# A change to a kernel

A Trainium2 kernel in raw Bass. Each change is traced through the code before it is run; then its result is given, and at the end why.

## The inputs

From the reference program:

~~~python
kernel_name = 'mk_adj_preln_d2_adj_r2_2c888b'
_drawn_inputs = setup_inputs
def setup_inputs(seed: int=0):
    np.random.seed(seed)
    _w = jnp.asarray
    def _rec_inputs():
        import jax
        import jax.numpy as jnp
        _gk = jax.random.key(seed)
        x = -0.001003 + 1 * jax.random.normal(jax.random.fold_in(_gk, 1), (6144, 128), jnp.float32)
        _a = jax.random.bernoulli(jax.random.fold_in(_gk, 2), 0.000325521, (6144, 6144))
        adj = _a.astype(jnp.int32)
        return (x, adj)
    x, adj = _rec_inputs()
    def _L0_gnn_setup():
        import jax, jax.numpy as jnp
        import numpy as np
        M = 6144
        N = 6144
        D = 128
        TEMPERATURE = 0.07
        NEG_PAD = jnp.float32(-2 ** 32 + 1)
        key = jax.random.key(seed)
        k1, k2, k3, k4 = jax.random.split(key, 4)
        xx_anchor = jax.random.normal(k1, (M, D), dtype=jnp.float32)
        inp = jax.random.normal(k2, (N, D), dtype=jnp.float32)
        adj = (jax.random.uniform(k3, (M, N)) < 0.002).astype(jnp.int32)
        limit = jnp.sqrt(6.0 / (D + D)).astype(jnp.float32)
        weight = jax.random.uniform(k4, (D, D), minval=-limit, maxval=limit, dtype=jnp.float32)
        return {'xx_anchor': xx_anchor, 'input': inp, 'adj': adj, 'weight': weight}
    _L0_gnn_all = _L0_gnn_setup()
    _L0_gnn_in = {k: v for k, v in _L0_gnn_all.items() if k in ('input', 'weight')}
    del _L0_gnn_all
    def _L1_gnn_setup():
        import jax, jax.numpy as jnp
        import numpy as np
        N = 4096
        IN = 128
        OUT = 128
        THR = 0.0001
        ALPHA = 0.2
        NEG = -1000000000.0
        key = jax.random.key(seed)
        k1, k2, k3, k4 = jax.random.split(key, 4)
        inp = jax.random.normal(k1, (N, IN), jnp.float32)
        W = jax.random.normal(k2, (IN, OUT), jnp.float32) * (1.414 * np.sqrt(2.0 / (IN + OUT)))
        a = jax.random.normal(k3, (2 * OUT, 1), jnp.float32) * (1.414 * np.sqrt(2.0 / (2 * OUT + 1)))
        adj = jax.random.randint(k4, (N, N), 0, 2, jnp.int32)
        return {'input': inp, 'W': W, 'a': a, 'adj': adj, 'M': N}
    _L1_gnn_all = _L1_gnn_setup()
    _L1_gnn_in = {k: v for k, v in _L1_gnn_all.items() if k in ('W', 'a')}
    del _L1_gnn_all
    return {'x': x, 'adj': adj, 'L0_gnn_input': _L0_gnn_in['input'], 'L0_gnn_weight': _L0_gnn_in['weight'], 'L1_gnn_W': _L1_gnn_in['W'], 'L1_gnn_a': _L1_gnn_in['a']}
def setup_inputs(seed=0):
    import zlib
    import numpy as np
    out = dict(_drawn_inputs(seed))
    spreads = {}
    factors = {}
    for name, (base, spread) in spreads.items():
        noise = np.random.default_rng([zlib.crc32(name.encode()), seed]).standard_normal(out[name].shape)
        drawn = base * np.exp(spread * noise) if base else spread * noise
        out[name] = jnp.asarray(drawn.astype(out[name].dtype))
    for name, factor in factors.items():
        out[name] = (out[name] * factor).astype(out[name].dtype)
    return out
~~~

## The kernel

This version passes the check below. Parts that the changes do not touch are left out, as marked.

~~~python
import concourse.bass as bass
from concourse import mybir
import itertools
from contextlib import ExitStack
F32 = mybir.dt.float32
BF16 = mybir.dt.bfloat16
I32 = mybir.dt.int32
U32 = mybir.dt.uint32
U8 = mybir.dt.uint8
F8 = mybir.dt.float8e4
ALU = mybir.AluOpType
ACT = mybir.ActivationFunctionType
AX = mybir.AxisListType.X
P = 128
# ... lines 15 to 36 left out
def rsqrt(nc, link, y, var, tmp, half):
    link(nc.vector.tensor_scalar(half, var, 0.5, None, ALU.mult))
    link(nc.vector.tensor_scalar(y.bitcast(I32), var.bitcast(I32), -0.5, RSQRT_SEED, ALU.mult, ALU.add))
    for _ in range(4):
        link(nc.vector.tensor_tensor(tmp, y, y, ALU.mult))
        link(nc.vector.tensor_tensor(tmp, tmp, half, ALU.mult))
        link(nc.vector.tensor_scalar(tmp, tmp, -1.0, 1.5, ALU.mult, ALU.add))
        link(nc.vector.tensor_tensor(y, y, tmp, ALU.mult))
def dense_path(nc, x, adj, inp, w0, w1, a, out):
    N, D = x.shape
    T = N // P
    C = 512
    NC = N // C
# ... lines 50 to 54 left out
    with ExitStack() as ctx:
        def sb(name, shape, dt=F32):
            return ctx.enter_context(nc.sbuf_tensor("d_" + name, shape, dt))
# ... lines 58 to 62 left out
        keys_t = sb("keys_t", [P, N])
        col_valid = sb("col_valid", [P, N], U8)
        adj_sb = sb("adj", [P, N], I32)
        mask = sb("mask", [P, N], U8)
        scores = sb("scores", [P, N])
# ... lines 68 to 131 left out
        def layer_norm_relu(link, xt):
            link(nc.vector.bn_stats(stats[:], xt))
            link(nc.vector.bn_aggr(mv[:], stats[:]))
            link(nc.vector.tensor_scalar(mv[:, 1:2], mv[:, 1:2], EPS, None, ALU.add))
# ... lines 136 to 138 left out
        with nc.Block() as block:
# ... lines 140 to 155 left out
            def _(act):
                with act.Fori(0, T) as t:
                    act.wait_ge(key_turned, t + 2)
                    nc.scalar.copy(keys_t[:, bass.ds(t * P, P)], tp_ps[0][:, 0:P]).then_inc(key_kept, 1)
        def attention(layer):
# ... lines 161 to 170 left out
            with nc.Block() as block:
                @block.sync
                def _(sp):
                    sp.sem_inc(adj_used, 1)
                    with sp.Fori(0, T) as t:
                        sp.wait_ge(adj_used, t + 1)
                        sp.dma_start(adj_sb[:], adj[bass.ds(t * P, P), :]).then_inc(adj_loaded, 16)
# ... lines 178 to 187 left out
                def _(dve):
                    link = Chain(dve, chain)
                    with dve.Fori(0, T) as t:
# ... lines 191 to 201 left out
                        for c in range(NC):
# ... lines 203 to 207 left out
                            else:
                                s_new = leak[:, c % 2, :]
                                link(nc.vector.tensor_scalar(s_new, keys_t[:, cs], src_now[:], None, ALU.add)
                                     if c else nc.vector.tensor_copy(src_now[:], src_all[:, bass.ds(t, 1)]))
                                if c == 0:
                                    link(nc.vector.tensor_scalar(s_new, keys_t[:, cs], src_now[:], None, ALU.add))
# ... lines 214 to 236 left out
                        if layer == 0:
                            link(nc.vector.scalar_tensor_tensor(xt, out_ps[:, 0:D], recip[:], xt, ALU.mult, ALU.add))
                        else:
                            link(nc.vector.scalar_tensor_tensor(z[:], out_ps[:, 0:D], factor[:], values[:, t, :],
                                                                ALU.mult, ALU.add))
                            nc.vector.tensor_scalar(zneg[:], z[:], 0.0, None, ALU.min).then_inc(z_r, 1)
                            link(nc.vector.tensor_scalar(z[:], z[:], 0.0, -1.0, ALU.max, ALU.add))
                            dve.wait_ge(e_r, t + 1)
                            link(nc.vector.tensor_tensor(z[:], z[:], zneg[:], ALU.add))
                            link(nc.vector.tensor_tensor(xt, xt, z[:], ALU.add))
# ... lines 247 to 311 left out
        with nc.Block() as block:
            @block.vector
            def _(dve):
                link = Chain(dve, chain)
                with dve.Fori(0, T) as t:
                    layer_norm_relu(link, x_all[:, t, :]).then_inc(hid_r, 1)
                    dve.wait_ge(parts_r, t + 1)
                    link(nc.vector.tensor_scalar(col_valid[:, bass.ds(t * P, P)], out_ps[:, 0:P], 0.0, None,
# ... lines 320 to 340 left out
            def _(act):
                with act.Fori(0, T) as t:
# ... lines 343 to 348 left out
                    nc.scalar.copy(keys_t[:, bass.ds(t * P, P)], sm_ps[:, 0:P]).then_inc(parts_kept, 1)
                    nc.scalar.copy(src_all[:, bass.ds(t, 1)], sm_ps[:, 2 * P:2 * P + 1]).then_inc(parts_kept, 1)
# ... lines 351 to 358 left out
def fast_path(nc, x, adj, inp, w0, w1, a, out, overflow):
    N, D = x.shape
    T = N // P
    B = 4
    SIZES = [B] * (T // B)
    PART = 16
    NB = len(SIZES)
    FROM = [sum(SIZES[:b]) for b in range(NB)]
    FOLD = 512
    BLOCKS = N // FOLD
    G = 3
    THIRD = N // G
    TB = THIRD // FOLD
    RING = 4
# ... lines 373 to 376 left out
    BG = B * G
# ... lines 378 to 380 left out
    REC = D + 3
# ... lines 382 to 385 left out
    PIECES = 3
    RW = PIECES * SLOTS
    GAP = 512.0
    Q = 8
    NQ = T // Q
    QG = Q * G
    PK = 3 * PIECES + 1
    inp_v = inp.rearrange("(p t) d -> p t d", p=P)
    a_v = a.rearrange("(k d) o -> d (k o)", k=2)
    tables = [nc.dram_tensor(f"table{g}", [THIRD, REC], F32, kind="Internal").ap() for g in range(G)]
    def rows_of(tensor, b, start=0):
        t0, size = FROM[b] - start, SIZES[b]
        return tensor[t0 * P:(t0 + size) * P, :].rearrange("(p j) d -> p j d", j=size)
    def table_of(b):
        g = FROM[b] * P // THIRD
        return rows_of(tables[g], b, g * THIRD // P)
    def last_of(g):
        return max(b for b in range(NB) if FROM[b] * P < (g + 1) * THIRD)
    ctx = ExitStack()
    with ctx:
        def sb(name, shape, dt=F32):
            return ctx.enter_context(nc.sbuf_tensor(name, shape, dt))
        def sem(name):
            return ctx.enter_context(nc.semaphore(name))
        def bank(name):
            return ctx.enter_context(nc.psum_tensor(name, [P, 512], F32))
        x_all = sb("x_all", [P, T, D])
        E0 = sb("E0", [P, T, REC])
        arena = sb("arena", [P, 2 * T * REC])
        inp_sb = E0[:].rearrange("p t c -> p (t c)")[:, 0:T * D].rearrange("p (t d) -> p t d", d=D)
        ring = arena[:, 0:RING * THIRD].bitcast(I32).rearrange("p (r c) -> p r c", r=RING)
        sign = arena[:, RING * THIRD:RING * THIRD * 3 // 2].bitcast(BF16).rearrange("p (r c) -> p r c", r=RING)
        E = [E0[:]] + [arena[:, i * T * REC:(i + 1) * T * REC].rearrange("p (t c) -> p t c", c=REC) for i in range(2)]
        X_late = arena[:, T * REC:T * REC + BG * D].rearrange("p (e d) -> p e d", d=D)
        R_all = sb("R_all", [P, T * G, P], F8)
        RT_all = sb("RT_all", [P, T * G, P], F8)
        ohs_all = sb("ohs_all", [P, T * G, SLOTS], BF16)
        idx_all = sb("idx_all", [P, T * G], U32)
        idx_near = sb("idx_near", [P, T, G], U32)
        src_all = sb("src_all", [P, T])
        pen_all = sb("pen_all", [P, T, SLOTS], BF16)
        empty_all = sb("empty_all", [P, T])
        keys = sb("keys", [P, 2, B, QUARTERS, 8], I32)
        cand = sb("cand", [P, B, LEVELS, NKEY])
        lists = sb("lists", [P, B, SLOTS])
        lists3 = sb("lists3", [P, 2, B, G, LP], BF16)
        code_f = sb("code_f", [P, B * NKEY])
        col_i = sb("col_i", [P, B * NKEY], I32)
        col_f = sb("col_f", [P, B * NKEY])
        exp_i = sb("exp_i", [P, B * NKEY], I32)
        top_i = sb("top_i", [P, B * NKEY], I32)
        above = sb("above", [P, G, B, SLOTS])
        cum = sb("cum", [P, G + 1, B])
        deg = sb("deg", [P, B, G], BF16)
        over_rest = sb("over_rest", [P, B * NKEY])
        over_key = sb("over_key", [P, B * QUARTERS])
        over_list = sb("over_list", [P, B])
        over_end = sb("over_end", [P, BG])
        over = sb("over", [P, 4])
        over1 = sb("over1", [P, 1])
        below = sb("below", [P, BG, P], BF16)
# ... lines 447 to 452 stand in the diff
        g3 = sb("g3", [P, PIECES, B, D], BF16)
        hx = sb("hx", [P, B, D])
        hx_t = sb("hx_t", [P, B, P])
        hid = sb("hid", [P, B, D])
        hid_t = sb("hid_t", [P, B, P])
        RTp = sb("RTp", [P, BG, P])
        s_e = sb("s_e", [P, 2, BG])
        s_w = sb("s_w", [P, BG])
        s3 = sb("s3", [P, BG, PIECES], BF16)
        pick3 = sb("pick3", [P, BG, PIECES, SLOTS], BF16)
        sc = sb("sc", [P, B, SLOTS])
        ex = sb("ex", [P, B, SLOTS])
        mi = sb("mi", [P, B, 2])
        mi_w = sb("mi_w", [P, B, 2])
        mi3 = sb("mi3", [P, B, PIECES, 2], BF16)
        mie = sb("mie", [P, BG, 2])
        d_e = sb("d_e", [P, BG])
        x_e = sb("x_e", [P, BG])
        p_e = sb("p_e", [P, BG])
        stats = sb("stats", [P, PART, 6])
        mv = sb("mv", [P, B, 2])
        var = sb("var", [P, B])
        rstd = sb("rstd", [P, B])
        shift = sb("shift", [P, B])
        half_var = sb("half_var", [P, B])
        newton = sb("newton", [P, B])
        mv_x = sb("mv_x", [P, PART, 2])
        var_x = sb("var_x", [P, PART])
        half_x = sb("half_x", [P, PART])
        newton_x = sb("newton_x", [P, PART])
        rstd_x = sb("rstd_x", [P, T])
        shift_x = sb("shift_x", [P, T])
        hs = sb("hs", [P, 2, B, REC])
        hs_b = hs[:].rearrange("p q b c -> p (q b c)").bitcast(BF16).rearrange("p (q b c) -> p q b c", q=2, b=B)
        cap = sb("cap", [P, B])
        dst_w = sb("dst_w", [P, B])
        ident = sb("ident", [P, P])
        step_of = sb("step_of", [P, P], BF16)
        ones = sb("ones", [P, P])
        inp_sum = sb("inp_sum", [P, D])
        tri_lt = sb("tri_lt", [P, P], BF16)
        tri_le = sb("tri_le", [P, P], BF16)
        bits = sb("bits", [P, BLOCKS, P], BF16)
        key_one = sb("key_one", [P, P], BF16)
        key_add = sb("key_add", [P, FOLD], BF16)
        iota_b = sb("iota_b", [P, P], BF16)
        slot_of = sb("slot_of", [P, BG, SLOTS], BF16)
        half_c = sb("half_c", [P, 1])
        zero_c = sb("zero_c", [P, 1])
        mean_b = sb("mean_b", [P, D])
        w_sb = sb("w_sb", [P, 2, D])
        w1_t = sb("w1_t", [P, P])
        w1_s = sb("w1_s", [P, 3])
        a_sb = sb("a_sb", [P, 3])
        K = [bank("K0"), bank("K1")]
        SA, SB = bank("SA"), bank("SB")
        G0, G1 = bank("G0"), bank("G1")
        W0, W1 = bank("W0"), bank("W1")
        def spread_bank(t):
            return [G0, G1, W0, G0][t]
        def one_hot_bank(k):
            return [G1, G0][k % 2]
        adj_loaded = [sem(f"adj_loaded{i}") for i in range(RING)]
        x_loaded, w_loaded, inp_loaded = sem("x_loaded"), sem("w_loaded"), sem("inp_loaded")
# ... lines 517 to 536 left out
        E_r = [[sem(f"E{g}_r{i}") for i in range(NQ)] for g in range(G)]
# ... lines 538 to 541 left out
        def tiles(b):
            return bass.ds(FROM[b], SIZES[b])
        def edges(b):
            return bass.ds(FROM[b] * G, SIZES[b] * G)
# ... lines 546 to 548 left out
        def x_of(b):
            return X_late if b == NB - 1 else X[:, b % 2]
# ... lines 551 to 558 left out
        X_flat = X[:].rearrange("p q e d -> p (q e d)")
        def late(start):
            return X_flat[:, start:start + B * D].rearrange("p (b d) -> p b d", d=D)
        RTp2 = [RTp[:], X_flat[:, 0:BG * P].rearrange("p (e r) -> p e r", r=P)]
        z = [late(BG * P), late(BG * P + B * D)]
        zr = [late(BG * P + 2 * B * D), hid[:]]
# ... lines 565 to 586 left out
        def rows4(j):
            return bass.ds(j * B, B)
        def rows8(i):
            return bass.ds(i * Q, Q)
        def edges8(i):
            return bass.ds(i * QG, QG)
        with nc.Block() as block:
            @block.sync
            def _(sp):
                def store(b):
                    sp.wait_ge(rec_r, b + 1)
                    sp.dma_start(table_of(b), hs[:, b % 2, 0:SIZES[b], :]).then_inc(table_stored[b % 2], 16)
                for n in range(NB):
                    for u in range(SIZES[n]):
                        for third in range(G):
                            load = (FROM[n] + u) * G + third
                            wait(sp, signed, load - RING + 1)
                            sp.dma_start(ring[:, load % RING, :],
                                         rows_of(adj, n)[:, u, third * THIRD:(third + 1) * THIRD]
                                         ).then_inc(adj_loaded[load % RING], 16)
                            if load == RING - 1:
                                sp.dma_start(w_sb[:, 0, :], w0).then_inc(w_loaded, 16)
                                sp.dma_start(w_sb[:, 1, :], w1).then_inc(w_loaded, 16)
                                sp.dma_start(a_sb[:, 0:2], a_v, allow_slow_non_contiguous=True).then_inc(w_loaded, 16)
                                full = (NB - 2) * B
                                sp.dma_start(x_all[:, 0:full, :].rearrange("p (b j) d -> p b j d", j=B),
                                             x[0:full * P, :].rearrange("(b p j) d -> p b j d", p=P, j=B)
                                             ).then_inc(x_loaded, 16)
                                for b in (NB - 2, NB - 1):
                                    sp.dma_start(x_all[:, tiles(b), :], rows_of(x, b)).then_inc(x_loaded, 16)
                            if load == 2 * RING - 1:
                                sp.dma_start(inp_sb, inp_v).then_inc(inp_loaded, 16)
                    if n >= 4:
                        store(n - 4)
                for b in range(NB - 4, NB):
                    store(b)
                for q in range(2):
                    sp.wait_ge(table_stored[q], 16 * len(range(q, NB, 2)))
                def own(j):
                    for b in halves(j):
                        at = FROM[b] - j * B
                        sp.dma_start(hs[:, j % 2, at:at + SIZES[b], :], table_of(b)).then_inc(h2_r[j % 2], 16)
                own(0)
                own(1)
                for j in range(T // B):
                    if j + 2 < T // B:
                        sp.wait_ge(z_r, j + 1)
                        own(j + 2)
                    sp.wait_ge(out_r, j + 1)
                    for b in halves(j):
                        sp.dma_start(rows_of(out, b), x_all[:, tiles(b), :]).then_inc(out_stored, 16)
                sp.wait_ge(out_stored, 16 * NB)
            @block.gpsimd
            def _(pool):
                link = Chain(pool, pool_chain)
                pool.memset(half_c[:], -0.5)
                pool.memset(bits[:], 0.0)
                pool.memset(key_one[:], 0.0)
                link(pool.memset(key_add[:], 0.0))
                for b in range(BLOCKS):
                    last = pool.affine_select(out=bits[:, b, :], in_=bits[:, b, :], compare_op=ALU.not_equal,
                                       fill=float(FOLD // 2 << b), base=0, pattern=[[-1, P]], channel_multiplier=1)
                link(last)
                link(pool.memset(key_one[0:1, :], 1.0))
                link(pool.memset(key_one[32:33, :], 1.0))
                link(pool.memset(key_add[0:1, :], float(FOLD // 2 << BLOCKS)))
                pool.iota(key_add[32:33, :], pattern=[[1, FOLD]], base=-(FOLD // 2), channel_multiplier=0,
                          allow_small_or_imprecise_dtypes=True).then_inc(key_const, 1)
                pool.wait_ge(key_const, 1)
                pool.memset(ident[:], 0.0)
                pool.memset(tri_lt[:], 1.0)
                pool.memset(tri_le[:], 1.0)
# ... lines 659 to 664 stand in the diff
                pool.affine_select(out=ident[:], in_=ident[:], compare_op=ALU.not_equal, fill=1.0, base=0,
                                   pattern=[[-1, P]], channel_multiplier=1)
                link(pool.affine_select(out=step_of[:], in_=step_of[:], compare_op=ALU.not_equal, fill=1.0, base=0,
                                        pattern=[[-1, P]], channel_multiplier=1))
                pool.affine_select(out=step_of[:], in_=step_of[:], compare_op=ALU.not_equal, fill=-1.0, base=1,
                                   pattern=[[-1, P]], channel_multiplier=1)
                pool.affine_select(out=tri_lt[:], in_=tri_lt[:], compare_op=ALU.is_gt, fill=0.0, base=0,
                                   pattern=[[1, P]], channel_multiplier=-1)
                pool.affine_select(out=tri_le[:], in_=tri_le[:], compare_op=ALU.is_ge, fill=0.0, base=0,
                                   pattern=[[1, P]], channel_multiplier=-1)
                pool.iota(iota_b[:], pattern=[[1, P]], base=0, channel_multiplier=0,
                          allow_small_or_imprecise_dtypes=True)
                pool.iota(slot_of[:], pattern=[[0, BG], [-1, SLOTS]], base=0, channel_multiplier=1,
                          allow_small_or_imprecise_dtypes=True).then_inc(pool_const, 1)
                pool.wait_ge(pool_const, 1)
                link.reset()
                def neighbours(b, first, last):
                    pool.wait_ge(idx_r, b + 1)
                    if b < NB - 1:
                        wait(pool, att_r, b - 1)
                    for e in range(first, last):
# ... lines 686 to 692 stand in the diff
                        pool.wait_ge(mean_kept, 1)
                    pool.wait_ge(empty_r, b + 1)
                    size = SIZES[b]
                    link(pool.tensor_tensor(mean_w[:, 0:size], mean_b[:].unsqueeze(1).broadcast_to([P, size, D]),
                                            empty_all[:, tiles(b)].unsqueeze(2).broadcast_to([P, size, D]), ALU.mult))
                def add_mean(b):
                    pool.wait_ge(hx_r, b + 1)
                    pool.tensor_tensor(x_all[:, tiles(b), :], x_all[:, tiles(b), :], mean_w[:, 0:SIZES[b]], ALU.add
                                       ).then_inc(mean_added, 1)
                    pool.wait_ge(mean_added, b + 1)
                def pause():
                    for _ in range(2):
                        link(pool.memset(mean_w[:], 0.0))
                def records(g, first, last):
# ... lines 707 to 713 stand in the diff
                def third_stored(g):
                    for q in range(2):
                        pool.wait_ge(table_stored[q], 16 * len(range(q, last_of(g) + 1, 2)))
                EARLY = 8
                for n in range(1, NB):
                    neighbours(n - 1, 0, BG // 2)
                    if n >= 2:
                        scale_mean(n - 2)
                        add_mean(n - 2)
                    neighbours(n - 1, BG // 2, BG)
                    if n == EARLY:
                        pool.wait_ge(inp_summed, 1)
                        third_stored(0)
                    if n >= EARLY:
                        for k in range(3):
                            first = 12 * (n - EARLY) + 4 * k
                            if first + 4 <= FROM[n]:
                                pool.wait_ge(folded, min((FROM[n] + SIZES[n]) * G + 2 * k + 2, T * G))
                                records(0, first, first + 4)
                pool.wait_ge(folded, T * G)
                scale_mean(NB - 2)
                add_mean(NB - 2)
                third_stored(1)
                records(1, 0, 2 * Q)
                neighbours(NB - 1, 0, BG // 2)
                scale_mean(NB - 1)
                add_mean(NB - 1)
                neighbours(NB - 1, BG // 2, BG)
                records(1, 2 * Q, 5 * Q)
                records(0, FROM[NB - 1], T)
                third_stored(2)
                records(2, 0, 2 * Q)
                records(1, 5 * Q, T)
                records(2, 2 * Q, T)
            @block.scalar
            def _(act):
                link = Chain(act, act_chain)
                act.wait_ge(key_const, 1)
                def convert(n, c):
                    load = FROM[n] * G + c
                    act.wait_ge(adj_loaded[load % RING], (load // RING + 1) * 16)
                    wait(act, folded, load - RING + 1)
                    nc.scalar.activation(sign[:, load % RING, :], ring[:, load % RING, :], ACT.Sign, bias=half_c[:],
                                         scale=1.0).then_inc(signed, 1)
                def hidden_x(b):
                    act.wait_ge(ln_x_r, (FROM[b] + SIZES[b] - 1) // PART + 1)
                    wait(act, hx_turned, b)
                    for t in range(SIZES[b]):
                        tile = FROM[b] + t
                        last = nc.scalar.activation(hx[:, t, :], x_all[:, tile, :], ACT.Relu,
                                                    bias=shift_x[:, tile:tile + 1], scale=rstd_x[:, tile:tile + 1])
                    last.then_inc(hx_r, 1)
                def keep_turned_x(b):
                    act.wait_ge(hx_turned, b + 1)
                    wait(act, g_made, b)
                    nc.scalar.copy(hx_t[:, 0:SIZES[b]], cols(W0, b)).then_inc(hx_kept, 1)
                def keep_high(b):
                    act.wait_ge(g_made, b + 1)
                    wait(act, spread_r, FROM[b])
                    nc.scalar.copy(g3[:, 0, 0:SIZES[b]], cols(W0, b)).then_inc(g_high, 1)
                def keep_R(b):
                    for i in range(0, SIZES[b] * G, 4):
                        width = min(4, SIZES[b] * G - i)
                        act.wait_ge(R_made, RPARTS[b] + i // 4 + 1)
                        nc.scalar.copy(R_all[:, bass.ds(FROM[b] * G + i, width), :],
                                       one_hot_bank(i // 4)[:, 0:width * P].rearrange("p (e r) -> p e r", r=P),
                                       saturate=False).then_inc(R_r, 1)
                def keep_RT(b):
                    for i in range(0, SIZES[b] * G, 4):
                        width = min(4, SIZES[b] * G - i)
                        act.wait_ge(RT_made, RPARTS[b] + i // 4 + 1)
                        nc.scalar.copy(RT_all[:, bass.ds(FROM[b] * G + i, width), :],
                                       one_hot_bank(parts_of(b) + i // 4)[:, 0:width * P].rearrange("p (e r) -> p e r", r=P),
                                       saturate=False).then_inc(RT_r, 1)
                def keep_h(b):
                    act.wait_ge(h_r, b + 1)
                    wait(act, table_stored[b % 2], 16 * (b // 2))
                    nc.scalar.copy(hs[:, b % 2, 0:SIZES[b], 0:D], cols(W1, b)).then_inc(h_kept, 1)
                def exponent(b):
                    act.wait_ge(centred, b + 1)
                    nc.scalar.activation(ex[:, 0:SIZES[b]], sc[:, 0:SIZES[b]], ACT.Exp, bias=zero_c[:],
                                         scale=1.0 / TEMPERATURE).then_inc(ex_r, 1)
                def exponent_of_edges(b):
                    act.wait_ge(d_r, b + 1)
                    nc.scalar.activation(x_e[:, 0:SIZES[b] * G], d_e[:, 0:SIZES[b] * G], ACT.Exp, bias=zero_c[:],
                                         scale=1.0 / TEMPERATURE).then_inc(exp_e_r, 1)
                def hidden(b):
                    act.wait_ge(ln_r, b + 1)
                    wait(act, hid_turned, b)
                    for t in range(SIZES[b]):
                        last = nc.scalar.activation(hid[:, t, :], x_all[:, FROM[b] + t, :], ACT.Relu,
                                                    bias=shift[:, t:t + 1], scale=rstd[:, t:t + 1])
                    last.then_inc(hid_r, 1)
                def keep_turned(b):
# ... lines 808 to 810 left out
                for n in range(NB + 5):
# ... lines 812 to 846 left out
                    if n == 1:
                        act.wait_ge(mean_r, 1)
                        nc.scalar.mul(mean_b[:], W1[:, 0:D], 1.0 / N).then_inc(mean_kept, 1)
# ... lines 850 to 870 left out
            def _(dve):
# ... lines 872 to 877 left out
                tt, ts, stt = nc.vector.tensor_tensor, nc.vector.tensor_scalar, nc.vector.scalar_tensor_tensor
# ... lines 879 to 887 left out
                def decode(b):
                    q, size = b % 2, SIZES[b]
                    w = size * NKEY
                    dve.wait_ge(keys_used, FROM[b] + size)
                    kk = keys[:, q, 0:size].rearrange("p b q e -> p (b q e)")
                    copy(code_f[:, 0:w], kk)
                    worst = over_key[:, 0:size * QUARTERS].rearrange("p (b q) -> p b q", q=QUARTERS)
                    tt(worst, worst, keys[:, q, 0:size, :, 7], ALU.max)
                    link(ts(col_i[:, 0:w], kk, FOLD - 1, None, ALU.bitwise_and))
                    link(ts(col_f[:, 0:w], col_i[:, 0:w], float(1 - (BIAS_E + KEY_BITS) * FOLD), None, ALU.add))
                    for level in range(LEVELS):
                        ts(exp_i[:, 0:w], code_f[:, 0:w].bitcast(I32), 23, None, ALU.logical_shift_right)
                        link(ts(top_i[:, 0:w], code_f[:, 0:w].bitcast(I32), 0x7F800000, None, ALU.bitwise_and))
                        stt(cand[:, 0:size, level, :], exp_i[:, 0:w].rearrange("p (b e) -> p b e", b=size), float(FOLD),
                            col_f[:, 0:w].rearrange("p (b e) -> p b e", b=size), ALU.mult, ALU.add)
                        link(tt(code_f[:, 0:w], code_f[:, 0:w], top_i[:, 0:w].bitcast(F32), ALU.subtract))
                    tt(over_rest[:, 0:w], over_rest[:, 0:w], code_f[:, 0:w], ALU.max)
                def list_columns(b):
                    q, size = b % 2, SIZES[b]
                    for t in range(size):
                        last = nc.vector.max(lists[:, t, 0:8], cand[:, t].rearrange("p l e -> p (l e)"))
                    link(last)
                    for t in range(size):
                        last = nc.vector.match_replace(cand[:, t].rearrange("p l e -> p (l e)"), lists[:, t, 0:8],
                                                       cand[:, t].rearrange("p l e -> p (l e)"), -FAR)
                    link(last)
                    for t in range(size):
                        last = nc.vector.max(lists[:, t, 8:16], cand[:, t].rearrange("p l e -> p (l e)"))
                    link(last)
                    for g in range(G):
                        last = ts(above[:, g, 0:size], lists[:, 0:size], float(g * THIRD), None, ALU.is_gt)
                    link(last)
                    link(nc.vector.reduce_sum(cum[:, 0:G, 0:size], above[:, :, 0:size], AX))
                    tt(deg[:, 0:size].rearrange("p b g -> p g b"), cum[:, 0:G, 0:size], cum[:, 1:G + 1, 0:size], ALU.subtract
                       ).then_inc(deg_r, 1)
                def spread_lists(b):
                    q, size = b % 2, SIZES[b]
                    ts(pen_all[:, tiles(b), :], above[:, 0, 0:size], -1.0, FAR, ALU.add, ALU.mult)
                    tt(over_list[:, 0:size], over_list[:, 0:size], lists[:, 0:size, SLOTS - 1], ALU.max)
                    ts(empty_all[:, tiles(b)], cum[:, 0, 0:size], 0.0, None, ALU.is_equal).then_inc(empty_r, 1)
                    per_third = lists[:, 0:size].unsqueeze(2).broadcast_to([P, size, G, SLOTS])
                    link(copy(lists3[:, q, 0:size, :, 0:SLOTS], per_third))
                    link(tt(lists3[:, q, 0:size, :, SLOTS:2 * SLOTS], per_third, lists3[:, q, 0:size, :, 0:SLOTS],
                            ALU.subtract))
                def ends_of_rows(b):
                    q, size = b % 2, SIZES[b]
                    n_e = size * G
                    dve.wait_ge(pref_r, b + 1)
                    tt(below[:, 0:n_e], iota_b[:].unsqueeze(1).broadcast_to([P, n_e, P]),
                       SA[:, BG:BG + n_e].unsqueeze(2).broadcast_to([P, n_e, P]), ALU.is_lt).then_inc(below_r, 1)
                    tt(lists3[:, q, 0:size, :, 2 * SLOTS].rearrange("p b g -> p g b"),
                       SA[:, 0:n_e].rearrange("p (b g) -> p g b", g=G), cum[:, 1:G + 1, 0:size], ALU.subtract)
                    tt(over_end[:, 0:n_e], over_end[:, 0:n_e], SA[:, BG:BG + n_e], ALU.max).then_inc(lists3_r, 1)
                def columns_of_edges(b):
                    size = SIZES[b]
                    n_e = size * G
                    dve.wait_ge(lists_r, b + 1)
                    copy(led[:, 0:n_e], SA[:, 0:n_e * LW].rearrange("p (e c) -> p e c", c=LW)).then_inc(lists_kept, 1)
                    dve.wait_ge(lists_kept, b + 1)
                    link(tt(ohs_all[:, edges(b), :], slot_of[:, 0:n_e],
                            led[:, 0:n_e, 2 * SLOTS:2 * SLOTS + 1].broadcast_to([P, n_e, SLOTS]), ALU.is_equal))
# ... lines 949 to 955 stand in the diff
                    last.then_inc(idx_r, 1)
                def record(b):
                    q, size = b % 2, SIZES[b]
                    dve.wait_ge(h_r, b + 1)
                    part = small_of(b).rearrange("p (b c) -> p b c", c=3)
                    copy(src_all[:, tiles(b)], part[:, :, 0])
                    link(ts(cap[:, 0:size], part[:, :, 2], 0.0, 2 * FAR, ALU.not_equal, ALU.mult))
                    dve.wait_ge(h_kept, b + 1)
                    dst = hs[:, q, 0:size, D + 2]
                    pieces = hs_b[:, q, 0:size]
                    link(stt(dst, cap[:, 0:size], -FAR, part[:, :, 1], ALU.add, ALU.min))
                    link(copy(pieces[:, :, 2 * D], dst))
                    link(tt(dst_w[:, 0:size], dst, pieces[:, :, 2 * D], ALU.subtract))
                    link(copy(pieces[:, :, 2 * D + 1], dst_w[:, 0:size]))
                    tt(pieces[:, :, 2 * D + 2], dst_w[:, 0:size], pieces[:, :, 2 * D + 1], ALU.subtract).then_inc(rec_r, 1)
                def score(b):
                    n_e = SIZES[b] * G
                    dve.wait_ge(X_r[b], n_e * 16)
                    for t in range(SIZES[b]):
                        dve.wait_ge(spread_r, FROM[b] + t + 1)
                        prod = spread_bank(t)[:, 0:G * P].rearrange("p (g d) -> p g d", g=G)
                        link(tt(prod, prod, x_of(b)[:, t * G:(t + 1) * G, :], ALU.mult))
                        last = nc.vector.reduce_sum(s_e[:, b % 2, t * G:(t + 1) * G], prod, AX)
                        last.then_inc(spread_used, 1)
                def pieces_of_scores(b):
                    n_e = SIZES[b] * G
                    s, parts = s_e[:, b % 2, 0:n_e], s3[:, 0:n_e]
                    dve.wait_ge(spread_used, FROM[b] + SIZES[b])
                    link(copy(parts[:, :, 0], s))
                    link(tt(s_w[:, 0:n_e], s, parts[:, :, 0], ALU.subtract))
                    link(copy(parts[:, :, 1], s_w[:, 0:n_e]))
                    link(tt(parts[:, :, 2], s_w[:, 0:n_e], parts[:, :, 1], ALU.subtract))
                    tt(pick3[:, 0:n_e], ohs_all[:, edges(b), :].unsqueeze(2).broadcast_to([P, n_e, PIECES, SLOTS]),
                       parts.unsqueeze(3).broadcast_to([P, n_e, PIECES, SLOTS]), ALU.mult).then_inc(so_r, 1)
                def split_g(b):
                    size = SIZES[b]
                    dve.wait_ge(g_high, b + 1)
                    link(tt(g_r[:, 0:size], cols(W0, b), g3[:, 0, 0:size], ALU.subtract))
                    link(copy(g3[:, 1, 0:size], g_r[:, 0:size]))
                    tt(g3[:, 2, 0:size], g_r[:, 0:size], g3[:, 1, 0:size], ALU.subtract).then_inc(g3_r, 1)
                def centre(b):
                    size = SIZES[b]
                    score_, top = sc[:, 0:size], mi[:, 0:size, 0]
                    dve.wait_ge(rows_r, b + 1)
                    link(nc.vector.reduce_sum(score_, SB[:, 0:size * RW].rearrange("p (b c s) -> p b s c", b=size, c=PIECES), AX))
                    link(tt(score_, score_, pen_all[:, tiles(b), :], ALU.add))
                    link(nc.vector.reduce_max(top, score_, AX))
                    tt(score_, score_, mi[:, 0:size, 0:1].broadcast_to([P, size, SLOTS]), ALU.subtract).then_inc(centred, 1)
                def normalise(b):
                    size = SIZES[b]
                    parts = mi3[:, 0:size]
                    dve.wait_ge(ex_r, b + 1)
                    link(nc.vector.reduce_sum(sm[:, 0:size], ex[:, 0:size], AX))
                    link(nc.vector.reciprocal(mi[:, 0:size, 1], sm[:, 0:size]))
                    link(copy(parts[:, :, 0, :], mi[:, 0:size]))
                    link(tt(mi_w[:, 0:size], mi[:, 0:size], parts[:, :, 0, :], ALU.subtract))
                    link(copy(parts[:, :, 1, :], mi_w[:, 0:size]))
                    tt(parts[:, :, 2, :], mi_w[:, 0:size], parts[:, :, 1, :], ALU.subtract).then_inc(p_r, 1)
                def differences(b):
                    n_e = SIZES[b] * G
                    dve.wait_ge(pe_r, b + 1)
                    link(nc.vector.reduce_sum(
                        mie[:, 0:n_e], SB[:, B * RW:B * RW + n_e * 2 * PIECES].rearrange("p (e c k) -> p e k c", c=PIECES, k=2),
                        AX))
                    tt(d_e[:, 0:n_e], s_e[:, b % 2, 0:n_e], mie[:, 0:n_e, 0], ALU.subtract).then_inc(d_r, 1)
                def shares(b):
                    n_e = SIZES[b] * G
                    dve.wait_ge(exp_e_r, b + 1)
                    link(tt(p_e[:, 0:n_e], x_e[:, 0:n_e], mie[:, 0:n_e, 1], ALU.mult))
                    wait(dve, att_r, b)
                    tt(RTp[:, 0:n_e], RT_all[:, edges(b), :], p_e[:, 0:n_e].unsqueeze(2).broadcast_to([P, n_e, P]), ALU.mult
                       ).then_inc(RTp_r, 1)
                def rsqrt_of(rstd_, var_, half_, newton_):
                    link(ts(rstd_.bitcast(I32), var_.bitcast(I32), -0.5, RSQRT_SEED, ALU.mult, ALU.add))
                    for _ in range(3):
                        link(tt(newton_, rstd_, rstd_, ALU.mult))
                        link(tt(newton_, newton_, half_, ALU.mult))
                        link(stt(rstd_, newton_, 1.5, rstd_, ALU.add, ALU.mult))
                def norms_of_x(k):
                    part = bass.ds(k * PART, PART)
# ... lines 1036 to 1041 left out
                    ts(var_x[:], mv_x[:, :, 1], EPS, None, ALU.add)
                    link(ts(half_x[:], mv_x[:, :, 1], EPS, -0.5, ALU.add, ALU.mult))
                    rsqrt_of(rstd_x[:, part], var_x[:], half_x[:], newton_x[:])
                    stt(shift_x[:, part], mv_x[:, :, 0], -1.0, rstd_x[:, part], ALU.mult, ALU.mult).then_inc(ln_x_r, 1)
                def add_attention(b):
                    dve.wait_ge(mean_added, b + 1)
                    dve.wait_ge(att_r, b + 1)
                    link(tt(x_all[:, tiles(b), :], x_all[:, tiles(b), :], cols(att_of(b), b), ALU.add))
# ... lines 1050 to 1055 left out
                def norms(b):
                    ts(var[:], mv[:, :, 1], EPS, None, ALU.add)
                    link(ts(half_var[:], mv[:, :, 1], EPS, -0.5, ALU.add, ALU.mult))
# ... lines 1059 to 1116 left out
                ts(over[:, 0:1], over[:, 0:1], float(FOLD), None, ALU.is_ge)
                ts(over[:, 1:2], over[:, 1:2], float(FOLD), None, ALU.is_ge)
                ts(over[:, 2:3], over[:, 2:3], 0.0, None, ALU.is_gt)
                link(ts(over[:, 3:4], over[:, 3:4], float(P), None, ALU.is_gt))
# ... lines 1121 to 1123 left out
                def take(i):
                    for g in range(G):
                        dve.wait_ge(E_r[g][i], Q * 16)
                        pieces = E[g][:, rows8(i), D:D + 2].bitcast(BF16)[:, :, 0:PIECES]
# ... lines 1128 to 1132 left out
                def centre2(i):
                    dve.wait_ge(rows2_r, i + 1)
                    link(nc.vector.reduce_sum(sc2, S2[i % 2][:, 0:Q * RW].rearrange("p (t c s) -> p t s c", t=Q, c=PIECES), AX))
                    link(tt(sc2, sc2, src_all[:, rows8(i)].unsqueeze(2).broadcast_to([P, Q, SLOTS]), ALU.add))
                    link(stt(sc2, sc2, ALPHA, sc2, ALU.mult, ALU.max))
                    link(tt(sc2, sc2, pen_all[:, rows8(i), :], ALU.add))
                    copy(pk[:, :, 0], src_all[:, rows8(i)])
                    ts(vm2, sc2, -0.1 * FAR, None, ALU.is_gt)
# ... lines 1141 to 1155 left out
                def differences2(i):
# ... lines 1157 to 1160 left out
                    for g in range(G):
                        last = tt(u_e[:, :, g], E[g][:, rows8(i), D + 2], m[:, :, g, 0], ALU.add)
# ... lines 1163 to 1165 left out
                    ts(u_e, u_e, 0.0, None, ALU.min).then_inc(d2_r, 1)
# ... lines 1167 to 1171 left out
                def shares2(j):
                    wait(dve, att2_r, j - 1)
                    e = bass.ds(j * BG, BG)
                    w = w_e[:, (j % 2) * BG:(j % 2 + 1) * BG]
                    tt(RTp2[j % 2], RT_all[:, e, :], w.unsqueeze(2).broadcast_to([P, BG, P]), ALU.mult).then_inc(RTp2_r, 1)
                def add_own(j):
                    dve.wait_ge(att2_r, j + 1)
                    dve.wait_ge(h2_r[j % 2], 16 * sum(len(halves(k)) for k in range(j % 2, j + 1, 2)))
                    tt(z[j % 2], quads(att2[j % 4]), h2[j % 2], ALU.add).then_inc(z_r, 1)
                def result(j):
                    dve.wait_ge(z_r, j + 1)
                    link(stt(x_all[:, rows4(j), :], z[j % 2], 0.0, x_all[:, rows4(j), :], ALU.max, ALU.add))
                    dve.wait_ge(e_r, j + 1)
                    stt(x_all[:, rows4(j), :], zr[j % 2], -1.0, x_all[:, rows4(j), :], ALU.add, ALU.add).then_inc(out_r, 1)
# ... lines 1186 to 1210 left out
            def _(pe):
                mm, tr = nc.tensor.matmul, nc.tensor.transpose
                pe.wait_ge(key_const, 1)
                def fold(n, c):
# ... lines 1215 to 1222 left out
                    for j in range(TB):
                        last = mm(bank_[:], bits[:, third * TB + j, :], sign[:, load % RING, j * FOLD:(j + 1) * FOLD],
# ... lines 1225 to 1236 left out
                def first_edges(b):
# ... lines 1238 to 1240 left out
                    n_e = SIZES[b] * G
                    rhs = deg[:, 0:SIZES[b]].rearrange("p b g -> p (b g)")
                    mm(SA[:, 0:n_e], tri_lt[:], rhs, start=True, stop=True)
                    mm(SA[:, BG:BG + n_e], tri_le[:], rhs, start=True, stop=True).then_inc(pref_r, 1)
# ... lines 1245 to 1283 left out
                def edge_shares(b):
                    pe.wait_ge(p_r, b + 1)
                    for t in range(SIZES[b]):
                        for g in range(G):
                            e = t * G + g
                            at = B * RW + e * 2 * PIECES
                            last = mm(SB[:, at:at + 2 * PIECES], R_all[:, FROM[b] * G + e, :],
# ... lines 1291 to 1397 left out
                def attend2(j):
                    pe.wait_ge(RTp2_r, j + 1)
                    wait(pe, z_r, j - 3)
                    for t in range(B):
                        for g in range(G):
                            last = mm(att2[j % 4][:, t * D:(t + 1) * D], RTp2[j % 2][:, t * G + g, :],
                                      E[g][:, j * B + t, 0:D], start=(g == 0), stop=(g == G - 1))
# ... lines 1405 to 1436 left out
~~~

## The check

Each version is built for the chip and then run in the instruction-level simulator with its race detector on. The run must end, and the outputs must be finite and agree with the reference within bounds. A version can fail by a data race, a semaphore race, a deadlock, NaN or inf, wrong values, a read of memory that it has not written, or a refusal by the build. The simulator fills memory that was never written with NaN and refuses most reads of bytes that still belong to an earlier tile. The race detector takes semaphore waits and drains, with what follows from them, as order. Queue order serves between TensorE's matmuls and transposes, except in the row-tile case below; on another engine it does not order a compute instruction's write after an earlier compute instruction's read, whatever the distance. It also counts as data races, when nothing orders them, two engines on one PSUM bank and 32-partition quadrant, reads included; two matmuls from different row tiles of one tiling mode into one bank and quadrant; and two Pool instructions in which different Q7 cores both read or both write the same 16 partitions, the cores being counted from each operand's start partition. A wait on an engine's compute instruction covers its earlier compute instructions. Most reads of SBUF or PSUM bytes last written under another tensor's name are refused, padding included.

## Change 1, to the kernel above

~~~diff
--- before.py
+++ after.py
@@ -447,6 +447,7 @@
         led = sb("led", [P, BG, LW])
         pick = sb("pick", [P, BG, 2, SLOTS])
         idx_f = sb("idx_f", [P, BG])
+        no_edge = sb("no_edge", [P, BG])
         X = sb("X", [P, 2, BG, D])
         mean_w = sb("mean_w", [P, B, D])
         g_r = sb("g_r", [P, B, D])
@@ -659,6 +660,9 @@
                 pool.memset(ones[:], 1.0)
                 pool.memset(a_sb[:, 2:3], 1.0)
                 pool.memset(cum[:, G, :], 0.0)
+                pool.memset(X[:], 0.0)
+                pool.memset(E0[:, (T * D) // REC:T, :], 0.0)
+                pool.memset(arena[:, RING * THIRD * 3 // 2:2 * T * REC], 0.0)
                 pool.memset(hs[:], 0.0)
                 pool.memset(step_of[:], 0.0)
                 link(pool.memset(zero_c[:], 0.0))
@@ -686,7 +690,8 @@
                         at = FROM[b] * G + e
                         pool.indirect_dma_start(
                             out=x_of(b)[:, e, :], out_offset=None, in_=inp,
-                            in_offset=bass.IndirectOffsetOnAxis(ap=idx_all[:, at:at + 1], axis=0)
+                            in_offset=bass.IndirectOffsetOnAxis(ap=idx_all[:, at:at + 1], axis=0),
+                            bounds_check=N - 1, oob_is_err=False
                         ).then_inc(X_r[b], 16)
                 def scale_mean(b):
                     if b == 0:
@@ -707,7 +712,8 @@
                     for t in range(first, last):
                         pool.indirect_dma_start(
                             out=E[g][:, t, :], out_offset=None, in_=tables[g],
-                            in_offset=bass.IndirectOffsetOnAxis(ap=idx_near[:, t, g:g + 1], axis=0)
+                            in_offset=bass.IndirectOffsetOnAxis(ap=idx_near[:, t, g:g + 1], axis=0),
+                            bounds_check=THIRD - 1, oob_is_err=False
                         ).then_inc(E_r[g][t // Q], 16)
                         if t % FEW == FEW - 1:
                             pause()
@@ -949,7 +955,9 @@
                     link(tt(pick[:, 0:n_e], ohs_all[:, edges(b), :].unsqueeze(2).broadcast_to([P, n_e, 2, SLOTS]),
                             led[:, 0:n_e, 0:2 * SLOTS].rearrange("p e (c s) -> p e c s", c=2), ALU.mult))
                     link(nc.vector.reduce_sum(idx_f[:, 0:n_e], pick[:, 0:n_e].rearrange("p e c s -> p e (c s)"), AX))
-                    ts(idx_all[:, edges(b)], idx_f[:, 0:n_e], 1.0, -1.0, ALU.max, ALU.add)
+                    link(ts(no_edge[:, 0:n_e], idx_f[:, 0:n_e], 0.0, 2.0 * N, ALU.is_equal, ALU.mult))
+                    link(tt(idx_f[:, 0:n_e], idx_f[:, 0:n_e], no_edge[:, 0:n_e], ALU.add))
+                    ts(idx_all[:, edges(b)], idx_f[:, 0:n_e], -1.0, None, ALU.add)
                     for g in range(G):
                         last = ts(idx_near[:, tiles(b), g], idx_f[:, 0:n_e].rearrange("p (b g) -> p b g", g=G)[:, :, g],
                                   float(g * THIRD + 1), float(-g * THIRD - 1), ALU.max, ALU.add)
~~~

### Trace

1. The hunks, in order.
   - `no_edge`, a new SBUF tensor [128, 12] F32.
   - Three Pool memsets placed before `pool_const`: all of `X`, `E0[:, (T*D)//REC:T, :]`, and the arena from column `RING*THIRD*3//2` up.
   - `bounds_check=N - 1, oob_is_err=False` on the gather into `x_of(b)`.
   - The same on the gather into `E[g]`, with `THIRD - 1`.
   - In `columns_of_edges`, `idx_f` gets 2N added where it is zero, through `no_edge`, and the clamp for `idx_all` is replaced by a plain -1.

2. Constants. N = 6144, D = 128, so T = 48, B = 4, G = 3, BG = 12, THIRD = 2048, REC = 131, RING = 4 and NB = 12. `no_edge` adds 48 bytes per partition before padding, so growth is small. The full sum cannot be formed because some constants are left out.

3. `no_edge` and the index arithmetic. DVE writes `no_edge[:, 0:n_e]` inside `link`, then reads it in the `tt`, also linked. The last `ts` and the three `idx_near` writes read `idx_f` afterwards. For an empty slot, `idx_f` goes 0 -> 12288, and `idx_all` is 12287, above 6143. `idx_near` for g = 0, 1, 2 is 12287, 10239 and 8191, all above 2047. A used slot holds column + 1, so column 0 gives 0 and column 6143 gives 6143. A used slot in third 2 with column 4096 gives 4097 - 4097 = 0. The operands are SBUF tensors of one shape, and `no_edge` is written before it is read under its own name. The arithmetic is sound.

4. `memset(X[:])`. Can it collide with the first gather into `x_of(0)`? The gathers are issued by Pool after `pool.wait_ge(pool_const, 1)`. The increment comes from the `slot_of` iota, later on Pool, and a wait on an engine's compute instruction covers its earlier compute instructions. The gathers are ordered after it.

5. The arena memset. Columns run from 4*2048*3//2 = 12288 to 2*48*131 = 12576. `ring` covers 0..8191 and `sign` covers 8192..12287. `X_late` is columns 6288..7823. None of these reaches 12288, so adjacency loads and sign writes cannot touch the cleared range. `E[2]`, columns 6288..12575, does include it, but its gathers are issued much later by Pool. No overlap with early traffic.

6. The E0 memset. `(T*D)//REC` = 6144//131 = 46, since 46*131 = 6026 and 47*131 = 6157. The memset therefore writes flat columns 6026..6287 of `E0`. Meanwhile `inp_sb = E0[:]...[:, 0:T * D]` covers flat columns 0..6143. The two share columns 6026..6143, 118 floats on every partition. The floor division cut the range one tile too low.

7. Is the load into `inp_sb` ordered against that memset? It is issued by SP: `if load == 2 * RING - 1: sp.dma_start(inp_sb, inp_v)`, at load 7, within n = 0 (loads 0..11). SP's waits before it are `wait(sp, signed, load - RING + 1)`. Loads 0..3 ask for 0 or less: -3, -2, -1 and 0 make no constraint. Loads 4, 5, 6 and 7 ask for 1, 2, 3 and 4. So the DMA leaves once four Sign activations have completed.

8. What do four Sign activations imply about Pool? ScalarE starts with `act.wait_ge(key_const, 1)`. `convert` waits for `adj_loaded[load % RING]` >= 16, and `folded` >= load - RING + 1, which is at most 0 for loads 0..3. So `signed` = 4 implies only `key_const` = 1. On Pool, `key_const` is incremented by the `key_add` iota, then `pool.wait_ge(key_const, 1)` follows, and only then come `ident`, `tri_lt`, `ones`, `cum` and the new memsets. The E0 memset thus lies after the signal and is not covered by it.

9. Could a later signal cover it instead? The one published after these memsets is `pool_const` (and Pool's own chain). SP's printed program has no wait on either before load 7. ScalarE's lines 812 to 846 are left out, so a `pool_const` wait ahead of the fourth conversion cannot be read there; the printed opening waits on `key_const` alone, and a separate early signal exists so that conversions need not wait for the other constants. In the other direction, Pool waits on nothing from `inp_loaded` before its memset. Neither side is ordered: a DMA write and a Pool write to the same SBUF bytes.

10. Consequence. If the memset lands last, 118 columns of `inp_sb` become zero and the input mean that feeds `mean_b` is wrong. If it lands first the values are right, but the pair is still two unordered writes.

11. The remaining gathers. A skipped row leaves the old bytes. For `X`, that is zero on first use and older gathered rows later, all finite. `X_late` holds old `ring` integers 0 or 1, tiny as floats. The Trainium skill does not say how an out-of-range index is treated; the flag's name implies a skipped row with the completion count kept.

12. Stale `E[0]`. For tiles 0..45 a skipped row retains `inp` floats. `take` reads `E[g][:, rows8(i), D:D + 2].bitcast(BF16)[:, :, 0:PIECES]`: elements 0 and 2 are low halves of two floats, arbitrary mantissa bits, and about 1 in 256 has an all-ones exponent. The density 0.000325521 gives about 2 edges a row, so roughly 85 of 128 slots per tile and third are used and some 43 are skipped. Over 46 tiles, that is about 4000 low halves and some 15 Inf or NaN patterns. Multiplying by a zero one-hot would keep NaN. The consuming lines 1128 to 1132 are left out, so this stays a strong suspicion, and it arises long after load 7.

13. Weighing. The unordered E0 pair comes first, near the start, and does not depend on which write wins. The NaN route through stale `E[0]` is later. Steps 3, 4 and 5 close. The forecast is a data race between Pool's E0 memset and the SP load into `inp_sb`.

Verdict before the run: it fails with a data race (chance of passing: 6 in 100).

### Result

The version failed with a data race.

~~~text
RaceCondition: Single-core race (core 0)
WRITE(E0) without proper synchronization with prior op WRITE(E0) which is Pool instruction #33, but this WRITE is only synchronized with Pool instructions through #25. The current op is SDMA packets on HWDGE queue of SP (qSPDynamicHW) engines 0,1,2,3,4,5,6,7,8,9,10,11,12,13,14,15 (#14 on engine 0).
Prior Instruction I-475 :  PL Memset out=[dt.float32@E0_set+6026:[[6288, 128], [1, 262]]] mode=Const constant=0 
Current Instruction I-70 :  SP DMACopy out=[dt.float32@E0_set:[[6288, 128], [1, 6144]]] in=[dt.float32@in_L0_gnn_input_set:[[6144, 128], [1, 6144]]] queue=qSPDynamicHW mode=Copy oob_is_err=True cce_op=AluOpType.bypass single_packet=False ant_dge_precooked=True  update:S[inp_loaded]+=16
~~~

## Trying a fix

Steps 6 to 9 found it: memset I-475 writes E0 columns 6026 to 6287, `inp_sb` load I-70 writes 0 to 6143, and SP knows Pool only through #25, not #33. The clear can follow `inp_summed`. Whole-`E0` clearing also ends step 12's stale halves; `X_late` needs likewise.

~~~diff
--- before.py
+++ after.py
@@ -662,5 +662,4 @@
                 pool.memset(cum[:, G, :], 0.0)
                 pool.memset(X[:], 0.0)
-                pool.memset(E0[:, (T * D) // REC:T, :], 0.0)
                 pool.memset(arena[:, RING * THIRD * 3 // 2:2 * T * REC], 0.0)
                 pool.memset(hs[:], 0.0)
@@ -730,4 +729,5 @@
                     if n == EARLY:
                         pool.wait_ge(inp_summed, 1)
+                        link(pool.memset(E0[:], 0.0))
                         third_stored(0)
                     if n >= EARLY:
@@ -749,4 +749,5 @@
                 records(0, FROM[NB - 1], T)
                 third_stored(2)
+                link(pool.memset(X_late, 0.0))
                 records(2, 0, 2 * Q)
                 records(1, 5 * Q, T)
~~~

`E0` is now cleared after its input sum and before its gathers, with the link ordering both. `X_late` is cleared after the last table stores, before gathers reuse those bytes in `E[2]`, so no input mantissa half remains as a piece. No space is added. The left-out consumers of `inp_sb` and `X_late` likely finish before these waits, as the original gathers needed. Skipped-row handling and other stale reads remain the main risk. Chance of passing: 72 in 100.

The patched version passed the check.

The pass confirms that the clear may sit after `inp_summed`, and nothing ran on a chip. The patch cures the race by moving the write. "The link ordering both" is loose: `inp_summed` orders the sum before the clear, the link the clear before the gathers. That `inp_summed` covers every read of `inp_sb` rests on left-out lines. The `X_late` clear was not tested alone. The early clear of the tail is given up.

## Why change 1 failed

The deciding rule is that a write by an engine and a write by a DMA to the same bytes, with no wait or drain leading from one to the other, are a race whichever lands last; it comes from the check. Before the change Pool had no such memset, so nothing on Pool wrote these columns that early. The Trainium skill's architecture overview calls unsynced concurrent access to one memory a real hazard, so the result on a chip could be wrong too: a late memset would zero loaded input. Which write lands last there was not run.

The trace in hindsight. Steps 6 to 8 decided it and hold. Step 9 rested on left-out ScalarE lines; the message settles that no Pool signal ordered the memset before the load.

Step 12's non-finite halves of stale input stay a suspicion: the first run stopped earlier, and the patched version clears all of `E0` before the first `records(0, ...)`, so no run tested them. Step 12 considers `E[0]` only; gathered rows in `X_late` lie under the first tiles of `E[2]` and could leave such halves too, which the patched version also clears. The pass fits step 11's reading of out-of-range indices as skipped rows that keep the completion count, but does not test it on its own.

To carry over. When a new memset clears the unused tail of a tensor that another view also fills, compute both ranges in flat elements, since flooring to whole tiles can reach back into the live part. Then check which semaphore, if any, orders the memset against the load.
